# A change to a kernel

A Trainium2 kernel in raw Bass. Each change is traced through the code before it is run; then its result is given, and at the end why.

## The inputs

The reference program's inputs, by name, type and shape:

~~~text
x: float32 [4, 256, 256]
ctx_1024: float32 [4, 256, 128]
L0_xattn_in_proj_w: float32 [256, 128]
L0_xattn_conv_w: float32 [256, 4]
L0_xattn_conv_b: float32 [256]
L0_xattn_x_proj_w: float32 [40, 256]
L0_xattn_dt_proj_w: float32 [256, 8]
L0_xattn_dt_proj_b: float32 [256]
L0_xattn_A_log: float32 [256, 16]
L0_xattn_D: float32 [256]
L0_ffn_w1: float32 [1024, 256]
L0_ffn_g1: float32 [256]
L0_ffn_w2: float32 [1024, 256]
L0_ffn_g2: float32 [256]
L0_ffn_w3: float32 [256, 1024]
L0_ffn_g3: float32 [1024]
~~~

## The kernel

This version passes the check below. Parts that the changes do not touch are left out, as marked.

~~~python
from contextlib import ExitStack
import numpy as np
import concourse.bass as bass
from concourse import mybir
ALU = mybir.AluOpType
ACT = mybir.ActivationFunctionType
AX = mybir.AxisListType.X
F32 = mybir.dt.float32
BF16 = mybir.dt.bfloat16
P = 128
B, L, DM, DI, DS, DC, DR = 4, 256, 128, 256, 16, 4, 8
D, H = 256, 1024
T = B * L
HALF = T // 2
NE = DI // P
NK = L // P
PAIRS = DS // 2
SPLIT = 3
QUAD = 32
DT_ROW = SPLIT * QUAD
XP = DT_ROW + DR
MAGIC = 12582912.0
LN_EPS, RMS_EPS, AMAX_MIN, QMAX = 1e-5, 1e-8, 1e-4, 127.0
C_CONVW, C_CONVB, C_DTB, C_ALOG, C_D, C_END = 0, 8, 10, 12, 44, 46
SLOTS = 14
BANK_B, BANK_C, BANK_Y, BANK_T, BANK_GATE, BANK_UP, BANK_OUT = 0, 2, 3, 4, 5, 6, 7
def build(nc, params, ctx_t, in_w, xproj_w, dt_w, x, w1, w2, w3, g12, g3, out):
    with ExitStack() as stack:
        def sb(name, shape, dt=F32):
            return stack.enter_context(nc.sbuf_tensor(name, shape, dt))
        def sem(name):
            return stack.enter_context(nc.semaphore(name))
        ps = stack.enter_context(nc.psum_tensor("ps", [P, 8, 512], F32))
        prm = sb("prm", [P, C_END])
        ctx_sb = sb("ctx_sb", [P, T])
        inw = sb("inw", [P, DI])
        xpw = sb("xpw", [P, NE, XP])
        dtw = sb("dtw", [P, DI])
        xin = sb("xin", [P, B, NK, D])
        wraw = sb("wraw", [P, 3, 2048])
        wq = sb("wq", [P, 3, 2048], BF16)
# ... lines 42 to 46 left out
        ones = sb("ones", [P, P])
        negm = sb("negm", [P, 1])
        rhalf = sb("rhalf", [P, 8])
        aneg = sb("aneg", [P, NE, DS])
        dhalf = sb("dhalf", [P, NE])
        xc = sb("xc", [P, NE, T])
        tmp = sb("tmp", [P, NE, T])
        u2 = sb("u2", [P, NE, T])
        ex = sb("ex", [P, NE, T])
        lo = sb("lo", [P, NE, T])
        pos = sb("pos", [P, NE, T])
        delta = sb("delta", [P, NE, T])
        du = sb("du", [P, NE, T])
        xd = sb("xd", [XP, T])
        parts = sb("parts", [DT_ROW, T], BF16)
        rest = sb("rest", [DT_ROW, 2, HALF])
        mid = sb("mid", [DT_ROW, 2, HALF], BF16)
        decay = sb("decay", [P, 2, 2, NE, L])
        bu = sb("bu", [P, 2, 2, NE, L])
        state = sb("state", [P, 2, 2, NE, L])
        hc = sb("hc", [P, 2, 2, NE, L])
        crow = sb("crow", [P, 2, 2, L])
        zhalf = sb("zhalf", [P, 8, L])
        zst = sb("zst", [P, 8, 6])
        zmv = sb("zmv", [P, 8, 2])
        zr = sb("zr", [P, 8])
        zb = sb("zb", [P, 8])
        wsum = sb("wsum", [P, 3])
        ws = sb("ws", [P, 8, 3])
        x1 = sb("x1", [P, 2, NK, D])
# ... lines 77 to 91 left out
        hsq = sb("hsq", [P, H], BF16)
# ... lines 93 to 102 left out
        sz = ex[:].rearrange("p e (c l) -> p (e c) l", l=L)
        tq = xc[:, 0, :].rearrange("p (k g d) -> p k g d", k=NK, g=2)
        xm = xc[:, 1, 0:NK * D].rearrange("p (k d) -> p k d", d=D)
        yd = ctx_sb[:, 0:NE * L].rearrange("p (e l) -> p e l", l=L)
# ... lines 107 to 113 stand in the diff
        wabs_done wtotal_done ws_step winv_done wln_in wln_done wat_done wtanh_done wq_done
        bcast_b bcast_c decay_done bmul_done scan_done crow_done hc_done y_done
        gate_add gate_done yt_done x1_done st_done mv_done vs_done rr_done xm_done centred amax_done am_done
        rcp_done fq_done c1_done cc_step cc_done tq_done tqt_done xq_done ab_done gtanh_done pm_done hid_done
        ssq_done hg_done ms_done r3_done rr3_done amax3_done am3_done rcp3_done f3_done hq_done hqt_ps
        hqt_done o_done out_done""".split()
# ... lines 120 to 122 left out
        def hidden_banks(b, hh):
            if b == B - 1:
                return (BANK_C, BANK_Y) if hh else (BANK_B, BANK_B + 1)
            return (BANK_T, BANK_OUT) if hh else (BANK_GATE, BANK_UP)
        def input_bank(b, k):
            return BANK_GATE if k and b < B - 1 else BANK_T
        def turned_banks(b, k):
# ... lines 130 to 156 stand in the diff
            for n, w in enumerate((w1, w2, w3)):
                sp.dma_start(wraw[:, n, :].rearrange("p (k o) -> p k o", o=w.shape[1]),
                             w.rearrange("(k p) o -> p k o", p=P)).then_inc(s["ld_w"], 16)
            sp.dma_start(g12b[:], g12.partition_broadcast(P)).then_inc(s["ld_g"], 16)
            sp.dma_start(g3b[:], g3.partition_broadcast(P)).then_inc(s["ld_g"], 16)
            for b in range(B):
                for k in range(NK):
                    sp.wait_ge(s["out_done"], NK * b + k + 1)
                    sp.dma_start(out[b, k * P:(k + 1) * P, :], ob[:, k, :]).then_inc(stored[k], 16)
            for k in range(NK):
# ... lines 167 to 193 stand in the diff
                    pe.wait_ge(s["bmul_done"], g - 1)
                if g == 2 * PAIRS:
                    pe.wait_ge(s["split1_done"], 1)
                for n in range(2):
                    last = pe.matmul(ps[:, BANK_B + g % 2, n * L:(n + 1) * L], sel[:, 2 * j + n, :],
                                     parts[:, b * L:(b + 1) * L], start=True, stop=True)
                last.then_inc(s["bcast_b"], 1)
            def spread_c(g):
                b, j = divmod(g, PAIRS)
                if g:
                    pe.wait_ge(s["crow_done"], g)
                for n in range(2):
                    last = pe.matmul(ps[:, BANK_C, n * L:(n + 1) * L], sel[:, DS + 2 * j + n, :],
                                     parts[:, b * L:(b + 1) * L], start=True, stop=True)
                last.then_inc(s["bcast_c"], 1)
            def sum_states(g):
                b, j = divmod(g, PAIRS)
                pe.wait_ge(s["hc_done"], g + 1)
                if j == 0 and b:
                    pe.wait_ge(s["gate_add"], b)
                for n in range(2):
                    last = pe.matmul(ps[:, BANK_Y, :], ident[:], hc[:, g % 2, n].rearrange("p e l -> p (e l)"),
                                     start=j == 0 and n == 0, stop=j == PAIRS - 1 and n == 1)
                last.then_inc(s["y_done"], 1)
            def gate_up(b, k, hh):
# ... lines 219 to 222 left out
                if b == B - 1:
                    pe.wait_ge(s["bmul_done"], B * PAIRS)
                    pe.wait_ge(s["crow_done"], B * PAIRS)
# ... lines 226 to 230 left out
                for g, bank in enumerate(hidden_banks(b, hh)):
                    for kt in range(2):
                        last = pe.matmul(ps[:, bank, :], xq[:, k, 2 * g + kt, :],
                                         wq[:, g, kt * H + hh * 512:kt * H + hh * 512 + 512],
                                         start=kt == 0, stop=kt == 1)
                last.then_inc(s["ab_done"], 1)
            def turn_hidden(b, k):
# ... lines 238 to 242 left out
                for r, bank in enumerate(turned_banks(b, k)):
                    for c in range(4):
                        at = (4 * r + c) * P
                        last = pe.transpose(ps[:, bank, c * P:(c + 1) * P], hg[:, k, at:at + P], ident[:])
                    last.then_inc(s["hqt_ps"], 1)
            def down(b, k):
# ... lines 249 to 253 left out
                for c in range(8):
                    last = pe.matmul(ps[:, out_bank(b, k), 0:D], hqt[:, k, c, :],
                                     wq[:, 2, c * D:(c + 1) * D], start=c == 0, stop=c == 7)
                last.then_inc(s["o_done"], 1)
# ... lines 258 to 263 stand in the diff
                        last = pe.transpose(ps[:, BANK_T, k * D + e * P:k * D + (e + 1) * P],
                                            yd[:, e, k * P:(k + 1) * P], ident[:])
                last.then_inc(s["yt_done"], 1)
            def turn_input(b, k):
                pe.wait_ge(s["tq_done"], NK * b + k + 1)
# ... lines 269 to 274 stand in the diff
                    pe.wait_ge(s["xq_done"], NK * b + k)
                for c in range(4):
# ... lines 277 to 282 stand in the diff
                if slot == 3:
                    for k in range(NK):
                        turn_input(b, k)
                if slot == 4 and b == 0:
                    pe.wait_ge(s["wq_done"], 3)
# ... lines 288 to 292 left out
                    down(b, 0)
                if slot == 10:
                    turn_hidden(b, 1)
                if slot == 11:
# ... lines 297 to 307 stand in the diff
                    spread_b(g + 3)
# ... lines 309 to 314 stand in the diff
                    ffn(b - 1, j)
            turn_gated(B - 1)
            turn_input(B - 1, 0)
            turn_hidden(B - 2, 0)
# ... lines 319 to 328 left out
            turn_hidden(B - 1, 1)
            down(B - 1, 1)
        @block.scalar
        def _(act):
# ... lines 333 to 379 stand in the diff
                    act.wait_ge(s["aneg_done"], 1)
                    act.wait_ge(s["consts"], 3)
                if j == 0 and b in (0, 2):
                    act.wait_ge(s["delta_done"], b // 2 + 1)
                if g >= 2:
                    act.wait_ge(s["scan_done"], g - 1)
                for n in range(2):
                    for e in range(NE):
                        last = act.activation(decay[:, g % 2, n, e, 1:L], delta[:, e, b * L + 1:(b + 1) * L],
                                              ACT.Exp, scale=aneg[:, e, 2 * j + n:2 * j + n + 1])
                last.then_inc(s["decay_done"], 1)
            def copy_c(g):
                act.wait_ge(s["bcast_c"], g + 1)
                if g >= 2:
                    act.wait_ge(s["hc_done"], g - 1)
                act.activation(crow[:, g % 2].rearrange("p n l -> p (n l)"), ps[:, BANK_C, :], ACT.Copy
                               ).then_inc(s["crow_done"], 1)
            def gate_tanh(b, k, hh):
# ... lines 398 to 403 left out
                act.activation(gt[:, m % 2, :], ps[:, hidden_banks(b, hh)[0], :], ACT.Tanh, scale=c1[:, k:k + 1]
                               ).then_inc(s["gtanh_done"], 1)
            def square(b, k):
# ... lines 407 to 412 left out
                act.activation(hsq[:], hb[:, k, :], ACT.Square, scale=float(H) ** -0.5,
                               accum_out=ssq[:, k:k + 1]).then_inc(s["ssq_done"], 1)
            def copy_hq(b, k):
                i = NK * b + k
                for r, bank in enumerate(turned_banks(b, k)):
# ... lines 418 to 420 left out
                    act.activation(hqt[:, k, 4 * r:4 * r + 4, :].rearrange("p c t -> p (c t)"), ps[:, bank, :],
                                   ACT.Identity, bias=negm[:, 0:1]).then_inc(s["hqt_done"], 1)
            def subtract_mean(b):
# ... lines 424 to 426 left out
                for k in range(NK):
                    last = act.activation(xm[:, k, :], x1[:, b % 2, k, :], ACT.Identity,
                                          bias=mv[:, k, 0:1], scale=-1.0)
                last.then_inc(s["xm_done"], 1)
            def copy_input(b, k):
# ... lines 432 to 434 left out
                act.activation(xq[:, k].rearrange("p c t -> p (c t)"), ps[:, input_bank(b, k), :],
                               ACT.Identity, bias=negm[:, 0:1]).then_inc(s["xq_done"], 1)
# ... lines 437 to 451 left out
            for g in range(B * PAIRS):
                b, j = divmod(g, PAIRS)
                if b >= 2:
                    ffn(b - 2, j + PAIRS)
                if b:
                    ffn(b - 1, j)
# ... lines 458 to 474 stand in the diff
            square(B - 2, 0)
            gate_tanh(B - 2, 1, 1)
            square(B - 2, 1)
# ... lines 478 to 490 left out
        def _(pool):
            pool.memset(ident[:], 0.0).then_inc(s["eye_ready"], 1)
            pool.memset(eye[:], 0.0).then_inc(s["eye_ready"], 1)
            pool.memset(ones[:], 1.0).then_inc(s["consts"], 1)
            pool.memset(decay[:, :, :, :, 0:1], 0.0).then_inc(s["consts"], 1)
            pool.wait_ge(s["eye_ready"], 2)
            pool.affine_select(out=ident[:], in_=ident[:], compare_op=ALU.not_equal, fill=1.0, base=0,
                               pattern=[[-1, P]], channel_multiplier=1).then_inc(s["consts"], 1)
            for q in range(SPLIT):
                pool.wait_ge(s["eye_ready"], 2 + q)
                pool.affine_select(out=eye[:], in_=eye[:], compare_op=ALU.not_equal, fill=1.0,
                                   base=-QUAD * q, pattern=[[-1, QUAD]], channel_multiplier=1
                                   ).then_inc(s["eye_ready"], 1)
# ... lines 504 to 511 stand in the diff
            pool.wait_ge(s["zscale_step"], 3)
            pool.tensor_scalar(zr[:], zb[:], 0.5, None, ALU.mult).then_inc(s["zscale_step"], 1)
            pool.wait_ge(s["zscale_step"], 4)
            pool.tensor_tensor(zb[:], zr[:], zmv[:, :, 0], ALU.mult).then_inc(s["zscale_step"], 1)
# ... lines 516 to 535 stand in the diff
                if g >= 2:
                    pool.wait_ge(s["y_done"], g - 1)
                pool.tensor_tensor(hc[:, g % 2], state[:, g % 2],
                                   crow[:, g % 2].unsqueeze(2).broadcast_to([P, 2, NE, L]), ALU.mult
                                   ).then_inc(s["hc_done"], 1)
            def hidden_g(b, k, hh):
                i = NK * b + k
                part = slice(hh * 512, (hh + 1) * 512)
# ... lines 544 to 548 left out
            def hidden_rms(b, k):
                i = NK * b + k
                kk = slice(k, k + 1)
                pool.wait_ge(s["ssq_done"], i + 1)
                pool.wait_ge(s["cc_done"], i + 1)
                pool.tensor_scalar(ms[:, kk], ssq[:, kk], ccsq[:, kk], RMS_EPS, ALU.mult, ALU.add
                                   ).then_inc(s["ms_done"], 1)
                pool.wait_ge(s["ms_done"], i + 1)
                pool.tensor_tensor(r3[:, kk], ms[:, kk], rhalf[:, 0:1], ALU.pow).then_inc(s["r3_done"], 1)
                pool.wait_ge(s["r3_done"], i + 1)
                pool.tensor_tensor(rr3[:, kk], r3[:, kk], cc[:, kk], ALU.mult).then_inc(s["rr3_done"], 1)
            def norm_scale(b, tiles):
                n, before = count(b, tiles)
                pool.wait_ge(s["mv_done"], n)
                pool.tensor_scalar(vs[:, tiles], mv[:, tiles, 1], 1.0 + RMS_EPS, LN_EPS * RMS_EPS, ALU.mult,
                                   ALU.add).then_inc(s["vs_done"], n - before)
                pool.wait_ge(s["vs_done"], n)
                pool.tensor_tensor(rr[:, tiles], vs[:, tiles], rhalf[:, tiles], ALU.pow
                                   ).then_inc(s["rr_done"], n - before)
            def dequant_scale(b, tiles):
                n, before = count(b, tiles)
                pool.wait_ge(s["c1_done"], n)
                pool.tensor_scalar(c2[:, tiles], am[:, tiles, 1], ws[:, 7, 1:2], None, ALU.mult
# ... lines 572 to 589 left out
            def centred(b):
                pool.wait_ge(s["xm_done"], b + 1)
                if b == 0:
                    pool.wait_ge(s["ld_g"], 32)
                else:
                    pool.wait_ge(s["tqt_done"], NK * b)
                pool.tensor_tensor(tq, xm.unsqueeze(2).broadcast_to([P, NK, 2, D]),
                                   g12b[:].unsqueeze(1).broadcast_to([P, NK, 2, D]), ALU.mult
                                   ).then_inc(s["centred"], NK)
            for g in range(B * PAIRS):
                b, j = divmod(g, PAIRS)
# ... lines 601 to 606 stand in the diff
                    ffn(b - 1, j)
            hidden_g(B - 2, 1, 0)
            hidden_rms(B - 2, 0)
            hidden_g(B - 2, 1, 1)
            norm_scale(B - 1, slice(0, 1))
            hidden_rms(B - 2, 1)
            dequant_scale(B - 1, slice(0, 1))
            norm_scale(B - 1, slice(1, 2))
            dequant_scale(B - 1, slice(1, 2))
            hidden_g(B - 1, 0, 0)
            hidden_g(B - 1, 0, 1)
            hidden_rms(B - 1, 0)
            hidden_g(B - 1, 1, 0)
            hidden_g(B - 1, 1, 1)
# ... lines 621 to 644 stand in the diff
            dve.memset(negm[:], -MAGIC)
            dve.wait_ge(s["ld_x"], 16)
            rows = xin[:].rearrange("p b k d -> p (b k) d")
            for i in range(8):
                dve.bn_stats(zst[:, i, :], rows[:, i, :]).then_inc(s["zst_done"], 1)
            for i in range(8):
# ... lines 651 to 684 stand in the diff
                dve.wait_ge(s["q_done"], 2 * (h + 1))
                dve.tensor_tensor(delta[:, :, half], tmp[:, :, half], pos[:, :, half], ALU.add
                                  ).then_inc(s["delta_done"], 1)
                dve.wait_ge(s["delta_done"], h + 1)
                dve.scalar_tensor_tensor(out=du[:, :, half], in0=u2[:, :, half], scalar=0.5,
                                         in1=delta[:, :, half], op0=ALU.mult, op1=ALU.mult
                                         ).then_inc(s["du_done"], 1)
            softplus(0)
            def times_b(g):
                b, j = divmod(g, PAIRS)
# ... lines 695 to 699 left out
                row = ps[:, BANK_B + g % 2, :].rearrange("p (n l) -> p n l", l=L)
                dve.tensor_tensor(bu[:, g % 2], row.unsqueeze(2).broadcast_to([P, 2, NE, L]),
                                  du[:, :, b * L:(b + 1) * L].unsqueeze(1).broadcast_to([P, 2, NE, L]),
                                  ALU.mult).then_inc(s["bmul_done"], 1)
            def scan(g):
                dve.wait_ge(s["decay_done"], g + 1)
                dve.wait_ge(s["bmul_done"], g + 1)
                if g >= 2:
                    dve.wait_ge(s["hc_done"], g - 1)
                dve.tensor_tensor_scan(state[:, g % 2].rearrange("p n e l -> p (n e l)"),
                                       decay[:, g % 2].rearrange("p n e l -> p (n e l)"),
                                       bu[:, g % 2].rearrange("p n e l -> p (n e l)"), 0.0,
                                       ALU.mult, ALU.add).then_inc(s["scan_done"], 1)
            def hidden(b, k, hh):
# ... lines 714 to 717 left out
                dve.scalar_tensor_tensor(out=pm[:], in0=gt[:, m % 2, :], scalar=1.0,
                                         in1=ps[:, hidden_banks(b, hh)[0], :], op0=ALU.add, op1=ALU.mult).then_inc(s["pm_done"], 1)
# ... lines 720 to 723 left out
                dve.tensor_tensor(hb[:, k, hh * 512:(hh + 1) * 512], pm[:],
                                  ps[:, hidden_banks(b, hh)[1], :], ALU.mult
# ... lines 726 to 731 left out
            def hidden_quant(b, k):
# ... lines 733 to 739 left out
                dve.reciprocal(rcp3[:, kk], am3[:, kk]).then_inc(s["rcp3_done"], 1)
# ... lines 741 to 747 left out
            def result(b, k):
# ... lines 749 to 752 left out
                dve.scalar_tensor_tensor(out=ob[:, k, :], in0=ps[:, out_bank(b, k), 0:D],
                                         scalar=so[:, k:k + 1], in1=x1[:, b % 2, k, :], op0=ALU.mult, op1=ALU.add).then_inc(s["out_done"], 1)
            def gate(b):
                dve.wait_ge(s["y_done"], PAIRS * (b + 1))
                if b:
                    dve.wait_ge(s["yt_done"], b)
                for e in range(NE):
                    last = dve.scalar_tensor_tensor(
                        out=yd[:, e, :], in0=u2[:, e, b * L:(b + 1) * L], scalar=dhalf[:, e:e + 1],
                        in1=ps[:, BANK_Y, e * L:(e + 1) * L], op0=ALU.mult, op1=ALU.add)
                last.then_inc(s["gate_add"], 1)
                dve.wait_ge(s["gate_add"], b + 1)
                dve.wait_ge(s["sz_done"], 2 * (b + 1))
                dve.tensor_tensor(yd, yd, sz[:, 2 * b:2 * b + 2, :], ALU.mult).then_inc(s["gate_done"], 1)
            def add_x(b):
                dve.wait_ge(s["yt_done"], b + 1)
                dve.tensor_tensor(x1[:, b % 2].rearrange("p k d -> p (k d)"), ps[:, BANK_T, :],
                                  xin[:, b].rearrange("p k d -> p (k d)"), ALU.add).then_inc(s["x1_done"], 1)
# ... lines 771 to 778 left out
            def centre(b, tiles):
                n, before = count(b, tiles)
                dve.wait_ge(s["mv_done"], n)
                for k in range(NK)[tiles]:
                    for g in range(2):
                        last = dve.scalar_tensor_tensor(out=tq[:, k, g, :], in0=x1[:, b % 2, k, :],
                                                        scalar=mv[:, k, 0:1], in1=g12b[:, g, :],
                                                        op0=ALU.subtract, op1=ALU.mult)
                last.then_inc(s["centred"], n - before)
            def input_quant(b, tiles):
# ... lines 789 to 798 left out
                dve.reciprocal(rcp[:, tiles], am[:, tiles]).then_inc(s["rcp_done"], n - before)
                dve.wait_ge(s["wat_done"], 1)
                dve.tensor_scalar(c1[:, tiles], am[:, tiles, 0], ws[:, 7, 0:1], None, ALU.mult
                                  ).then_inc(s["c1_done"], n - before)
                dve.wait_ge(s["rcp_done"], n)
                dve.scalar_tensor_tensor(out=fq[:, tiles], in0=rcp[:, tiles],
                                         scalar=QMAX if b == B - 1 else -QMAX,
# ... lines 806 to 808 left out
                for k in range(NK)[tiles]:
                    for g in range(2):
                        last = dve.tensor_scalar(tq[:, k, g, :], tq[:, k, g, :], fq[:, k, g:g + 1], MAGIC,
                                                 ALU.mult, ALU.add)
                    last.then_inc(s["tq_done"], 1)
            def ffn(b, slot):
# ... lines 815 to 828 left out
                    hidden_max(b, 1)
                if slot == 11:
                    hidden_quant(b, 1)
# ... lines 832 to 863 stand in the diff
                    ffn(b - 1, j)
            hidden(B - 2, 1, 0)
            hidden_max(B - 2, 0)
# ... lines 867 to 869 left out
            stats(B - 1, slice(0, 1))
            centre(B - 1, slice(0, 1))
            input_quant(B - 1, slice(0, 1))
            hidden_quant(B - 2, 0)
            hidden_max(B - 2, 1)
            stats(B - 1, slice(1, 2))
            centre(B - 1, slice(1, 2))
            input_quant(B - 1, slice(1, 2))
# ... lines 878 to 890 left out
def kernel(x, ctx_1024, L0_xattn_in_proj_w, L0_xattn_conv_w, L0_xattn_conv_b, L0_xattn_x_proj_w,
# ... lines 892 to 895 left out
    def halves(a):
        a = np.asarray(a).reshape(NE, P, -1)
        return a.transpose(1, 0, 2).reshape(P, -1)
    xw = np.asarray(L0_xattn_x_proj_w).T
    arrays = {
        "params": np.concatenate([halves(L0_xattn_conv_w), halves(L0_xattn_conv_b), halves(L0_xattn_dt_proj_b),
                                  halves(L0_xattn_A_log), halves(L0_xattn_D)], axis=1),
        "ctx_t": np.asarray(ctx_1024).reshape(T, DM).T,
# ... lines 904 to 920 left out
~~~

## The check

Each version is built for the chip and then run in the instruction-level simulator with its race detector on. The run must end, and the outputs must be finite and agree with the reference within bounds. A version can fail by a data race, a semaphore race, a deadlock, NaN or inf, wrong values, a read of memory that it has not written, or a refusal by the build. The simulator fills memory that was never written with NaN and refuses most reads of bytes that still belong to an earlier tile.

## Change 1, to the kernel above

~~~diff
--- before.py
+++ after.py
@@ -107,7 +107,7 @@
         ob = ctx_sb[:, NE * L:NE * L + NK * D].rearrange("p (k d) -> p k d", d=D)
         hb = tmp
         hg = lo
-        names = """ld_params ld_ctx ld_proj ld_x ld_w ld_g consts eye_ready sel_ready proj_done conv_init
+        names = """ld_params ld_in ld_ctx0 ld_ctx1 ld_proj ld_x ld_w ld_g consts eye_ready sel_ready proj_done conv_init
         conv_tap u_tanh u_done xdbl_done xd_done split_step split_done split1_step split1_done q_done dtpre_done abs_done softplus_exp
         relu_done lo_step lo_done ln_done delta_step delta_done du_done alog_exp aneg_done
         zst_done zmv_done zscale_step zscale_done zhalf_done ztanh_done sz_done
@@ -130,27 +130,39 @@
             return (BANK_B, BANK_B + 1) if k and b == B - 1 else (BANK_GATE, BANK_UP)
         def out_bank(b, k):
             return BANK_T if k and b == B - 1 else BANK_OUT
+        PROJ_BANK = (0, 1, BANK_GATE, BANK_UP)
+        DT_BANK = (BANK_C, BANK_Y, BANK_GATE, BANK_UP)
+        XP_BANK = (BANK_T, BANK_OUT)
         BOTH = slice(0, NK)
         def count(b, tiles):
             return NK * b + tiles.stop, NK * b + tiles.start
-        def split(eng, h, step, done):
+        def split(eng, h, step, done, stages=range(5)):
             half = slice(h * HALF, (h + 1) * HALF)
-            eng.wait_ge(s["xd_done"], h + 1)
-            eng.tensor_copy(parts[:, half], xd[0:DT_ROW, half]).then_inc(step, 1)
-            eng.wait_ge(step, 1)
-            eng.tensor_tensor(rest[:, h], xd[0:DT_ROW, half], parts[:, half], ALU.subtract).then_inc(step, 1)
-            eng.wait_ge(step, 2)
-            eng.tensor_copy(mid[:, h], rest[:, h]).then_inc(step, 1)
-            eng.wait_ge(step, 3)
-            eng.tensor_copy(parts[QUAD:2 * QUAD, half], mid[QUAD:2 * QUAD, h]).then_inc(step, 1)
-            eng.wait_ge(step, 4)
-            eng.tensor_tensor(parts[2 * QUAD:3 * QUAD, half], rest[2 * QUAD:3 * QUAD, h],
-                              mid[2 * QUAD:3 * QUAD, h], ALU.subtract).then_inc(done, 1)
+            for stage in stages:
+                if stage == 0:
+                    eng.wait_ge(s["xd_done"], h + 1)
+                    eng.tensor_copy(parts[:, half], xd[0:DT_ROW, half]).then_inc(step, 1)
+                if stage == 1:
+                    eng.wait_ge(step, 1)
+                    eng.tensor_tensor(rest[:, h], xd[0:DT_ROW, half], parts[:, half], ALU.subtract
+                                      ).then_inc(step, 1)
+                if stage == 2:
+                    eng.wait_ge(step, 2)
+                    eng.tensor_copy(mid[:, h], rest[:, h]).then_inc(step, 1)
+                if stage == 3:
+                    eng.wait_ge(step, 3)
+                    eng.tensor_copy(parts[QUAD:2 * QUAD, half], mid[QUAD:2 * QUAD, h]).then_inc(step, 1)
+                if stage == 4:
+                    eng.wait_ge(step, 4)
+                    eng.tensor_tensor(parts[2 * QUAD:3 * QUAD, half], rest[2 * QUAD:3 * QUAD, h],
+                                      mid[2 * QUAD:3 * QUAD, h], ALU.subtract).then_inc(done, 1)
         @block.sync
         def _(sp):
             sp.dma_start(prm[:], params).then_inc(s["ld_params"], 16)
-            sp.dma_start(inw[:], in_w).then_inc(s["ld_ctx"], 16)
-            sp.dma_start(ctx_sb[:], ctx_t).then_inc(s["ld_ctx"], 16)
+            sp.dma_start(inw[:], in_w).then_inc(s["ld_in"], 16)
+            for h in range(2):
+                half = slice(h * HALF, (h + 1) * HALF)
+                sp.dma_start(ctx_sb[:, half], ctx_t[:, half]).then_inc(s[f"ld_ctx{h}"], 16)
             sp.dma_start(xpw[:], xproj_w.rearrange("(e p) r -> p e r", p=P)).then_inc(s["ld_proj"], 16)
             sp.dma_start(dtw[DT_ROW:XP, :], dt_w).then_inc(s["ld_proj"], 16)
             sp.dma_start(xin[:], x.rearrange("b (k p) d -> p b k d", p=P)).then_inc(s["ld_x"], 16)
@@ -167,27 +179,29 @@
                 sp.wait_ge(stored[k], 16 * B)
         @block.tensor
         def _(pe):
-            pe.wait_ge(s["ld_ctx"], 32)
+            pe.wait_ge(s["ld_in"], 16)
             for h in range(2):
+                pe.wait_ge(s[f"ld_ctx{h}"], 16)
                 for e in range(NE):
-                    pe.matmul(ps[:, 2 * h + e, :], inw[:, e * P:(e + 1) * P], ctx_sb[:, h * HALF:(h + 1) * HALF],
-                              start=True, stop=True).then_inc(s["proj_done"], 1)
-            pe.wait_ge(s["ld_proj"], 32)
-            for h in range(2):
+                    pe.matmul(ps[:, PROJ_BANK[2 * h + e], :], inw[:, e * P:(e + 1) * P],
+                              ctx_sb[:, h * HALF:(h + 1) * HALF], start=True, stop=True).then_inc(s["proj_done"], 1)
+            def x_proj(h):
                 pe.wait_ge(s["u_done"], NE * (h + 1))
                 for e in range(NE):
-                    last = pe.matmul(ps[0:XP, 4 + h, :], xpw[:, e, :], u2[:, e, h * HALF:(h + 1) * HALF],
+                    last = pe.matmul(ps[0:XP, XP_BANK[h], :], xpw[:, e, :], u2[:, e, h * HALF:(h + 1) * HALF],
                                      start=e == 0, stop=e == NE - 1)
                 last.then_inc(s["xdbl_done"], 1)
-            for h in range(2):
+            def dt_proj(h):
                 pe.wait_ge(s["xd_done"], h + 1)
+                pe.wait_ge(s["conv_tap"], 6 * (h + 1))
                 for e in range(NE):
-                    pe.matmul(ps[:, 2 * h + e, :], dtw[DT_ROW:XP, e * P:(e + 1) * P],
+                    pe.matmul(ps[:, DT_BANK[2 * h + e], :], dtw[DT_ROW:XP, e * P:(e + 1) * P],
                               xd[DT_ROW:XP, h * HALF:(h + 1) * HALF], start=True, stop=True
                               ).then_inc(s["dtpre_done"], 1)
-            pe.wait_ge(s["wabs_done"], 3)
-            pe.wait_ge(s["consts"], 3)
-            pe.matmul(ps[:, 6, 0:3], ones[:], wsum[:], start=True, stop=True).then_inc(s["wtotal_done"], 1)
+            pe.wait_ge(s["ld_proj"], 32)
+            x_proj(0)
+            dt_proj(0)
+            x_proj(1)
             def spread_b(g):
                 b, j = divmod(g, PAIRS)
                 if g >= 2:
@@ -258,6 +272,8 @@
             def turn_gated(b):
                 if b:
                     pe.wait_ge(s["hid_done"], 2 * NK * b)
+                else:
+                    pe.wait_ge(s["winv_done"], 1)
                 pe.wait_ge(s["gate_done"], b + 1)
                 for k in range(NK):
                     for e in range(NE):
@@ -269,6 +285,8 @@
                 if input_bank(b, k) == BANK_GATE:
                     if b:
                         pe.wait_ge(s["hqt_done"], 2 * NK * b)
+                    else:
+                        pe.wait_ge(s["relu_done"], 4)
                 elif k == 0:
                     pe.wait_ge(s["x1_done"], b + 1)
                 else:
@@ -277,6 +295,12 @@
                     last = pe.transpose(ps[:, input_bank(b, k), c * P:(c + 1) * P],
                                         tq[:, k, c // 2, (c % 2) * P:(c % 2) * P + P], ident[:])
                 last.then_inc(s["tqt_done"], 1)
+            def early(g):
+                if g == 2:
+                    pe.wait_ge(s["wabs_done"], 3)
+                    pe.wait_ge(s["consts"], 3)
+                    pe.matmul(ps[:, BANK_T, 0:3], ones[:], wsum[:], start=True, stop=True
+                              ).then_inc(s["wtotal_done"], 1)
             def ffn(b, slot):
                 if slot == 0:
                     turn_gated(b)
@@ -297,11 +321,12 @@
                     down(b, 1)
             pe.wait_ge(s["sel_ready"], 1)
             pe.wait_ge(s["split_done"], 1)
-            pe.wait_ge(s["relu_done"], 4)
-            for g in range(3):
-                spread_b(g)
-                if g == 0:
-                    spread_c(g)
+            spread_b(0)
+            spread_b(1)
+            pe.wait_ge(s["relu_done"], 2)
+            spread_c(0)
+            dt_proj(1)
+            spread_b(2)
             for g in range(B * PAIRS):
                 b, j = divmod(g, PAIRS)
                 if g + 3 < B * PAIRS:
@@ -309,6 +334,8 @@
                 if g + 1 < B * PAIRS:
                     spread_c(g + 1)
                 sum_states(g)
+                if g < 2 * PAIRS:
+                    early(g)
                 if b >= 2:
                     ffn(b - 2, j + PAIRS)
                 if b:
@@ -333,47 +360,76 @@
             act.wait_ge(s["ld_params"], 16)
             act.activation(aneg[:].rearrange("p e n -> p (e n)"), prm[:, C_ALOG:C_D], ACT.Exp
                            ).then_inc(s["alog_exp"], 1)
-            for h in range(2):
+            def conv_now(h):
                 for e in range(NE):
                     act.wait_ge(s["proj_done"], 2 * h + e + 1)
-                    act.activation(xc[:, e, h * HALF:(h + 1) * HALF], ps[:, 2 * h + e, :], ACT.Identity,
+                    act.activation(xc[:, e, h * HALF:(h + 1) * HALF], ps[:, PROJ_BANK[2 * h + e], :], ACT.Identity,
                                    bias=prm[:, C_CONVB + e:C_CONVB + e + 1],
                                    scale=prm[:, C_CONVW + 4 * e + 3:C_CONVW + 4 * e + 4]).then_inc(s["conv_init"], 1)
-            for h in range(2):
+            def conv_tanh(h):
                 for e in range(NE):
-                    act.wait_ge(s["conv_tap"], 3 * (2 * h + e + 1))
+                    act.wait_ge(s["conv_tap"], 6 * h + 4 + e + 1)
                     act.activation(tmp[:, e, h * HALF:(h + 1) * HALF], xc[:, e, h * HALF:(h + 1) * HALF],
                                    ACT.Tanh, scale=0.5).then_inc(s["u_tanh"], 1)
             def sum_abs(n):
                 act.wait_ge(s["ld_w"], 48)
                 act.activation(wq[:, n, :], wraw[:, n, :], ACT.Abs, accum_out=wsum[:, n:n + 1]
                                ).then_inc(s["wabs_done"], 1)
-            sum_abs(0)
-            sum_abs(1)
-            for h in range(2):
+            def copy_xd(h):
                 act.wait_ge(s["xdbl_done"], h + 1)
-                act.activation(xd[:, h * HALF:(h + 1) * HALF], ps[0:XP, 4 + h, :], ACT.Copy, scale=0.5
+                act.activation(xd[:, h * HALF:(h + 1) * HALF], ps[0:XP, XP_BANK[h], :], ACT.Copy, scale=0.5
                                ).then_inc(s["xd_done"], 1)
-                if h == 0:
-                    sum_abs(2)
-            act.wait_ge(s["u_done"], 4)
-            for i in range(4):
-                h, e = divmod(i, 2)
+            def softplus_exp(h, e):
+                i = 2 * h + e
+                act.wait_ge(s["u_done"], i + 1)
                 act.wait_ge(s["dtpre_done"], i + 1)
                 half = slice(h * HALF, (h + 1) * HALF)
-                act.activation(tmp[:, e, half], ps[:, i, :], ACT.Abs,
+                act.activation(tmp[:, e, half], ps[:, DT_BANK[i], :], ACT.Abs,
                                bias=prm[:, C_DTB + e:C_DTB + e + 1]).then_inc(s["abs_done"], 1)
-                act.activation(pos[:, e, half], ps[:, i, :], ACT.Relu,
+                act.activation(pos[:, e, half], ps[:, DT_BANK[i], :], ACT.Relu,
                                bias=prm[:, C_DTB + e:C_DTB + e + 1]).then_inc(s["relu_done"], 1)
                 act.wait_ge(s["abs_done"], i + 1)
                 act.activation(ex[:, e, half], tmp[:, e, half], ACT.Exp, scale=-1.0
                                ).then_inc(s["softplus_exp"], 1)
-            act.wait_ge(s["softplus_exp"], 4)
-            for h in range(2):
+            def softplus_ln(h):
+                act.wait_ge(s["softplus_exp"], NE * (h + 1))
                 act.activation(tmp[:, :, h * HALF:(h + 1) * HALF], ex[:, :, h * HALF:(h + 1) * HALF], ACT.Ln,
                                bias=1.0).then_inc(s["ln_done"], 1)
-            act.wait_ge(s["wln_in"], 1)
-            act.activation(ws[:, 4, :], ws[:, 3, :], ACT.Ln).then_inc(s["wln_done"], 1)
+            conv_now(0)
+            conv_now(1)
+            conv_tanh(0)
+            sum_abs(0)
+            copy_xd(0)
+            conv_tanh(1)
+            softplus_exp(0, 0)
+            softplus_exp(0, 1)
+            softplus_ln(0)
+            copy_xd(1)
+            def z_tanh(i):
+                act.wait_ge(s["zscale_done"], 1)
+                act.wait_ge(s["lo_done"], 4 if i >= 2 else 2)
+                act.wait_ge(s["ln_done"], 2 if i >= 2 else 1)
+                act.activation(sz[:, i, :], xin[:].rearrange("p b k d -> p (b k) d")[:, i, :], ACT.Tanh,
+                               bias=zb[:, i:i + 1], scale=zr[:, i:i + 1]).then_inc(s["ztanh_done"], 1)
+            def w_tanh(n):
+                act.wait_ge(s["winv_done"], 1)
+                act.activation(wraw[:, n, :], wraw[:, n, :], ACT.Tanh, scale=ws[:, 1, n:n + 1]
+                               ).then_inc(s["wtanh_done"], 1)
+            def early(g):
+                if g in (0, 1):
+                    sum_abs(g + 1)
+                if g in (2, 3):
+                    softplus_exp(1, g - 2)
+                if g in (4, 5):
+                    z_tanh(g - 4)
+                if g in (5, 6, 7):
+                    w_tanh(g - 5)
+                if g == 8:
+                    softplus_ln(1)
+                    act.wait_ge(s["wln_in"], 1)
+                    act.activation(ws[:, 4, :], ws[:, 3, :], ACT.Ln).then_inc(s["wln_done"], 1)
+                if 10 <= g <= 15:
+                    z_tanh(g - 8)
             def decays(g):
                 b, j = divmod(g, PAIRS)
                 if g == 0:
@@ -458,17 +514,8 @@
                 if g:
                     copy_c(g - 1)
                 decays(g)
-                if b == 0:
-                    if j == 0:
-                        act.wait_ge(s["zscale_done"], 1)
-                        act.wait_ge(s["lo_done"], 4)
-                    act.activation(sz[:, j, :], xin[:].rearrange("p b k d -> p (b k) d")[:, j, :], ACT.Tanh,
-                                   bias=zb[:, j:j + 1], scale=zr[:, j:j + 1]).then_inc(s["ztanh_done"], 1)
-                    if 1 <= j <= 3:
-                        if j == 1:
-                            act.wait_ge(s["winv_done"], 1)
-                        act.activation(wraw[:, j - 1, :], wraw[:, j - 1, :], ACT.Tanh,
-                                       scale=ws[:, 1, j - 1:j]).then_inc(s["wtanh_done"], 1)
+                if g < 2 * PAIRS:
+                    early(g)
             copy_c(B * PAIRS - 1)
             gate_tanh(B - 2, 0, 1)
             gate_tanh(B - 2, 1, 0)
@@ -504,8 +551,17 @@
             pool.wait_ge(s["eye_ready"], 2 + SPLIT)
             pool.tensor_copy(sel[:], eye[:].unsqueeze(2).broadcast_to([DT_ROW, QUAD, P])
                              ).then_inc(s["sel_ready"], 1)
+            pool.memset(rhalf[:], -0.5).then_inc(s["zscale_step"], 1)
+            def add_lost(i):
+                h, e = divmod(i, 2)
+                half = slice(h * HALF, (h + 1) * HALF)
+                pool.wait_ge(s["lo_done"], i + 1)
+                pool.wait_ge(s["relu_done"], i + 1)
+                pool.tensor_tensor(pos[:, e, half], pos[:, e, half], lo[:, e, half], ALU.subtract
+                                   ).then_inc(s["q_done"], 1)
+            add_lost(0)
+            add_lost(1)
             pool.wait_ge(s["zmv_done"], 8)
-            pool.memset(rhalf[:], -0.5).then_inc(s["zscale_step"], 1)
             pool.tensor_scalar(zr[:], zmv[:, :, 1], LN_EPS, None, ALU.add).then_inc(s["zscale_step"], 1)
             pool.wait_ge(s["zscale_step"], 2)
             pool.tensor_tensor(zb[:], zr[:], rhalf[:], ALU.pow).then_inc(s["zscale_step"], 1)
@@ -516,20 +572,23 @@
             pool.wait_ge(s["zscale_step"], 5)
             pool.tensor_scalar(zb[:], zb[:], -1.0, None, ALU.mult).then_inc(s["zscale_done"], 1)
             pool.wait_ge(s["zscale_done"], 1)
-            for i in range(8):
+            def z_half(i):
                 pool.tensor_scalar(zhalf[:, i, :], xin[:].rearrange("p b k d -> p (b k) d")[:, i, :],
                                    zr[:, i:i + 1], zb[:, i:i + 1], ALU.mult, ALU.add
                                    ).then_inc(s["zhalf_done"], 1)
-            for i in range(4):
-                h, e = divmod(i, 2)
-                half = slice(h * HALF, (h + 1) * HALF)
-                pool.wait_ge(s["lo_done"], i + 1)
-                pool.wait_ge(s["relu_done"], i + 1)
-                pool.tensor_tensor(pos[:, e, half], pos[:, e, half], lo[:, e, half], ALU.subtract
-                                   ).then_inc(s["q_done"], 1)
-                if i == 1:
-                    split(pool, 1, s["split1_step"], s["split1_done"])
+            def early(g):
+                if g in (2, 3):
+                    z_half(g - 2)
+                if g in (4, 5, 6):
+                    split(pool, 1, s["split1_step"], s["split1_done"], [g - 4])
+                if g == 7:
+                    pool.wait_ge(s["hc_done"], g + 1)
+                    split(pool, 1, s["split1_step"], s["split1_done"], [3, 4])
                     pool.wait_ge(s["split1_done"], 1)
+                if g in (5, 6):
+                    add_lost(g - 3)
+                if 9 <= g <= 14:
+                    z_half(g - 7)
             def times_c(g):
                 pool.wait_ge(s["scan_done"], g + 1)
                 pool.wait_ge(s["crow_done"], g + 1)
@@ -601,6 +660,8 @@
                 if b and j == 3:
                     centred(b - 1)
                 times_c(g)
+                if g < 2 * PAIRS:
+                    early(g)
                 if b >= 2:
                     ffn(b - 2, j + PAIRS)
                 if b:
@@ -621,24 +682,37 @@
             hidden_rms(B - 1, 1)
         @block.vector
         def _(dve):
-            for i in range(4):
-                h, e = divmod(i, 2)
-                dve.wait_ge(s["conv_init"], i + 1)
-                acc = xc[:, e, h * HALF:(h + 1) * HALF].rearrange("p (b l) -> p b l", l=L)
-                src = ps[:, i, :].rearrange("p (b l) -> p b l", l=L)
+            def conv(h):
                 for back in range(1, DC):
-                    w = C_CONVW + DC * e + DC - 1 - back
-                    if back > 1:
-                        dve.wait_ge(s["conv_tap"], 3 * i + back - 1)
-                    dve.scalar_tensor_tensor(out=acc[:, :, back:L], in0=src[:, :, 0:L - back],
-                                             scalar=prm[:, w:w + 1], in1=acc[:, :, back:L], op0=ALU.mult,
-                                             op1=ALU.add).then_inc(s["conv_tap"], 1)
-            for i in range(4):
+                    for e in range(NE):
+                        if back == 1:
+                            dve.wait_ge(s["conv_init"], 2 * h + e + 1)
+                        else:
+                            dve.wait_ge(s["conv_tap"], 6 * h + 2 * (back - 2) + e + 1)
+                        acc = xc[:, e, h * HALF:(h + 1) * HALF].rearrange("p (b l) -> p b l", l=L)
+                        src = ps[:, PROJ_BANK[2 * h + e], :].rearrange("p (b l) -> p b l", l=L)
+                        w = C_CONVW + DC * e + DC - 1 - back
+                        dve.scalar_tensor_tensor(out=acc[:, :, back:L], in0=src[:, :, 0:L - back],
+                                                 scalar=prm[:, w:w + 1], in1=acc[:, :, back:L], op0=ALU.mult,
+                                                 op1=ALU.add).then_inc(s["conv_tap"], 1)
+            def silu(h):
+                for e in range(NE):
+                    half = slice(h * HALF, (h + 1) * HALF)
+                    dve.wait_ge(s["u_tanh"], 2 * h + e + 1)
+                    dve.scalar_tensor_tensor(out=u2[:, e, half], in0=tmp[:, e, half], scalar=1.0,
+                                             in1=xc[:, e, half], op0=ALU.add, op1=ALU.mult).then_inc(s["u_done"], 1)
+            def lost(i):
                 h, e = divmod(i, 2)
                 half = slice(h * HALF, (h + 1) * HALF)
-                dve.wait_ge(s["u_tanh"], i + 1)
-                dve.scalar_tensor_tensor(out=u2[:, e, half], in0=tmp[:, e, half], scalar=1.0,
-                                         in1=xc[:, e, half], op0=ALU.add, op1=ALU.mult).then_inc(s["u_done"], 1)
+                dve.wait_ge(s["softplus_exp"], i + 1)
+                dve.tensor_scalar(lo[:, e, half], ex[:, e, half], 1.0, None, ALU.add).then_inc(s["lo_step"], 1)
+                dve.wait_ge(s["lo_step"], i + 1)
+                dve.scalar_tensor_tensor(out=lo[:, e, half], in0=lo[:, e, half], scalar=-1.0,
+                                         in1=ex[:, e, half], op0=ALU.add, op1=ALU.subtract
+                                         ).then_inc(s["lo_done"], 1)
+            conv(0)
+            silu(0)
+            conv(1)
             dve.wait_ge(s["alog_exp"], 1)
             dve.tensor_scalar(aneg[:], aneg[:], -1.0, None, ALU.mult).then_inc(s["aneg_done"], 1)
             dve.tensor_scalar(dhalf[:], prm[:, C_D:C_END], 0.5, None, ALU.mult)
@@ -651,34 +725,29 @@
                 dve.wait_ge(s["zst_done"], i + 1)
                 dve.bn_aggr(zmv[:, i, :], zst[:, i, :]).then_inc(s["zmv_done"], 1)
             split(dve, 0, s["split_step"], s["split_done"])
-            for i in range(4):
-                h, e = divmod(i, 2)
-                half = slice(h * HALF, (h + 1) * HALF)
-                dve.wait_ge(s["softplus_exp"], i + 1)
-                dve.tensor_scalar(lo[:, e, half], ex[:, e, half], 1.0, None, ALU.add).then_inc(s["lo_step"], 1)
-                dve.wait_ge(s["lo_step"], i + 1)
-                dve.scalar_tensor_tensor(out=lo[:, e, half], in0=lo[:, e, half], scalar=-1.0,
-                                         in1=ex[:, e, half], op0=ALU.add, op1=ALU.subtract
-                                         ).then_inc(s["lo_done"], 1)
-            dve.wait_ge(s["wtotal_done"], 1)
-            dve.tensor_scalar(ws[:, 0, :], ps[:, 6, 0:3], 1.0 / (H * D), None, ALU.mult).then_inc(s["ws_step"], 1)
-            dve.wait_ge(s["ws_step"], 1)
-            dve.tensor_scalar(ws[:, 5, :], ws[:, 0, :], RMS_EPS, None, ALU.add).then_inc(s["ws_step"], 1)
-            dve.tensor_scalar(ws[:, 2, :], ws[:, 0, :], -1.0, 1.0, ALU.mult, ALU.add).then_inc(s["ws_step"], 1)
-            dve.wait_ge(s["ws_step"], 3)
-            dve.reciprocal(ws[:, 1, :], ws[:, 5, :]).then_inc(s["winv_done"], 1)
-            dve.reciprocal(ws[:, 6, :], ws[:, 2, :]).then_inc(s["ws_step"], 1)
-            dve.wait_ge(s["ws_step"], 4)
-            dve.scalar_tensor_tensor(out=ws[:, 2, :], in0=ws[:, 0, :], scalar=2.0, in1=ws[:, 6, :],
-                                     op0=ALU.mult, op1=ALU.mult).then_inc(s["ws_step"], 1)
-            dve.wait_ge(s["ws_step"], 5)
-            dve.tensor_scalar(ws[:, 3, :], ws[:, 2, :], 1.0, None, ALU.add).then_inc(s["wln_in"], 1)
-            dve.wait_ge(s["wln_in"], 1)
-            dve.scalar_tensor_tensor(out=ws[:, 5, :], in0=ws[:, 3, :], scalar=-1.0, in1=ws[:, 2, :],
-                                     op0=ALU.add, op1=ALU.subtract).then_inc(s["ws_step"], 1)
-            dve.reciprocal(ws[:, 6, :], ws[:, 3, :]).then_inc(s["ws_step"], 1)
-            dve.wait_ge(s["ws_step"], 7)
-            dve.tensor_tensor(ws[:, 5, :], ws[:, 5, :], ws[:, 6, :], ALU.mult).then_inc(s["ws_step"], 1)
+            silu(1)
+            lost(0)
+            lost(1)
+            def weight_scalars():
+                dve.wait_ge(s["wtotal_done"], 1)
+                dve.tensor_scalar(ws[:, 0, :], ps[:, BANK_T, 0:3], 1.0 / (H * D), None, ALU.mult).then_inc(s["ws_step"], 1)
+                dve.wait_ge(s["ws_step"], 1)
+                dve.tensor_scalar(ws[:, 5, :], ws[:, 0, :], RMS_EPS, None, ALU.add).then_inc(s["ws_step"], 1)
+                dve.tensor_scalar(ws[:, 2, :], ws[:, 0, :], -1.0, 1.0, ALU.mult, ALU.add).then_inc(s["ws_step"], 1)
+                dve.wait_ge(s["ws_step"], 3)
+                dve.reciprocal(ws[:, 1, :], ws[:, 5, :]).then_inc(s["winv_done"], 1)
+                dve.reciprocal(ws[:, 6, :], ws[:, 2, :]).then_inc(s["ws_step"], 1)
+                dve.wait_ge(s["ws_step"], 4)
+                dve.scalar_tensor_tensor(out=ws[:, 2, :], in0=ws[:, 0, :], scalar=2.0, in1=ws[:, 6, :],
+                                         op0=ALU.mult, op1=ALU.mult).then_inc(s["ws_step"], 1)
+                dve.wait_ge(s["ws_step"], 5)
+                dve.tensor_scalar(ws[:, 3, :], ws[:, 2, :], 1.0, None, ALU.add).then_inc(s["wln_in"], 1)
+                dve.wait_ge(s["wln_in"], 1)
+                dve.scalar_tensor_tensor(out=ws[:, 5, :], in0=ws[:, 3, :], scalar=-1.0, in1=ws[:, 2, :],
+                                         op0=ALU.add, op1=ALU.subtract).then_inc(s["ws_step"], 1)
+                dve.reciprocal(ws[:, 6, :], ws[:, 3, :]).then_inc(s["ws_step"], 1)
+                dve.wait_ge(s["ws_step"], 7)
+                dve.tensor_tensor(ws[:, 5, :], ws[:, 5, :], ws[:, 6, :], ALU.mult).then_inc(s["ws_step"], 1)
             def softplus(h):
                 half = slice(h * HALF, (h + 1) * HALF)
                 dve.wait_ge(s["ln_done"], h + 1)
@@ -832,32 +901,42 @@
                     result(b, 0)
                 if slot == 13:
                     result(b, 1)
+            def z_silu(i):
+                dve.wait_ge(s["ztanh_done"], i + 1)
+                dve.wait_ge(s["zhalf_done"], i + 1)
+                dve.scalar_tensor_tensor(out=sz[:, i, :], in0=sz[:, i, :], scalar=1.0, in1=zhalf[:, i, :],
+                                         op0=ALU.add, op1=ALU.mult).then_inc(s["sz_done"], 1)
+            def early(g):
+                if g in (3, 4):
+                    lost(g - 1)
+                if g == 4:
+                    weight_scalars()
+                if g in (5, 6):
+                    z_silu(g - 5)
+                if g in (6, 7, 8):
+                    n = g - 6
+                    dve.wait_ge(s["wtanh_done"], n + 1)
+                    dve.tensor_scalar(wq[:, n, :], wraw[:, n, :], MAGIC, MAGIC, ALU.add,
+                                      ALU.subtract).then_inc(s["wq_done"], 1)
+                if g == 9:
+                    softplus(1)
+                if g == 10:
+                    dve.wait_ge(s["wln_done"], 1)
+                    dve.wait_ge(s["ws_step"], 8)
+                    dve.tensor_tensor(ws[:, 6, :], ws[:, 4, :], ws[:, 5, :], ALU.subtract).then_inc(s["ws_step"], 1)
+                    dve.wait_ge(s["ws_step"], 9)
+                    dve.tensor_scalar(ws[:, 7, 1:3], ws[:, 6, 1:3], 0.5 / QMAX, None, ALU.mult)
+                    dve.tensor_scalar(ws[:, 7, 0:1], ws[:, 6, 0:1], 0.25 / QMAX, None, ALU.mult).then_inc(s["wat_done"], 1)
+                if 11 <= g <= 16:
+                    z_silu(g - 9)
             times_b(0)
             for g in range(B * PAIRS):
                 b, j = divmod(g, PAIRS)
                 if g + 1 < B * PAIRS:
                     times_b(g + 1)
                 scan(g)
-                if 1 <= g <= 8:
-                    i = g - 1
-                    dve.wait_ge(s["ztanh_done"], i + 1)
-                    dve.wait_ge(s["zhalf_done"], i + 1)
-                    dve.scalar_tensor_tensor(out=sz[:, i, :], in0=sz[:, i, :], scalar=1.0, in1=zhalf[:, i, :],
-                                             op0=ALU.add, op1=ALU.mult).then_inc(s["sz_done"], 1)
-                if g == 0:
-                    softplus(1)
-                if g == 1:
-                    dve.wait_ge(s["wln_done"], 1)
-                    dve.wait_ge(s["ws_step"], 8)
-                    dve.tensor_tensor(ws[:, 6, :], ws[:, 4, :], ws[:, 5, :], ALU.subtract).then_inc(s["ws_step"], 1)
-                    dve.wait_ge(s["ws_step"], 9)
-                    dve.tensor_scalar(ws[:, 7, 1:3], ws[:, 6, 1:3], 0.5 / QMAX, None, ALU.mult)
-                    dve.tensor_scalar(ws[:, 7, 0:1], ws[:, 6, 0:1], 0.25 / QMAX, None, ALU.mult).then_inc(s["wat_done"], 1)
-                if b == 0:
-                    if 3 <= j <= 5:
-                        dve.wait_ge(s["wtanh_done"], j - 2)
-                        dve.tensor_scalar(wq[:, j - 3, :], wraw[:, j - 3, :], MAGIC, MAGIC, ALU.add,
-                                          ALU.subtract).then_inc(s["wq_done"], 1)
+                if g < 3 * PAIRS:
+                    early(g)
                 if b >= 2:
                     ffn(b - 2, j + PAIRS)
                 if b:
~~~

### Trace

1. Hunks in order.
 - names: `ld_ctx` becomes `ld_in`, `ld_ctx0`, `ld_ctx1`.
 - Bank tables: PROJ_BANK (0,1,5,6), DT_BANK (2,3,5,6), XP_BANK (4,7). `split` gains stages.
 - Sync: ctx arrives in two DMAs.
 - PE prologue: per-half projection, `x_proj`, `dt_proj`; `wtotal` moves to bank 4 in `early(2)`. `turn_gated` and `turn_input` gain waits. `relu_done` 4 becomes 2 before `spread_c(0)`.
 - ACT: prologue split by half; `sum_abs(1)`, `sum_abs(2)`, second-half softplus and Ln move into the scan loop, and `z_tanh` and `w_tanh` are rescheduled within it.
 - Pool: `add_lost`, `z_half` and split 1 are spread over the loop.
 - DVE: conv taps interleaved; `lost`, `weight_scalars`, `z_silu`, wq and `softplus(1)` move into `early`.

2. Loads. `ld_in` reaches 16 from one DMA, and each ctx half has its own semaphore waited at 16 before its matmuls. The Trainium skill's DMA page says only the full 16 means the data landed and warns about two DMAs sharing a count; here no count is shared. Closed.

3. Conv counts. DVE increments `conv_tap` in the order back, then e: h=0 gives 1..6, h=1 gives 7..12. The wait `6 * h + 2 * (back - 2) + e + 1` gives 1,2 for back 2 and 3,4 for back 3; at h=1 it gives 7,8,9,10. Each names the previous tap of the same e. `conv_tanh` waits 5,6 and 11,12, the last taps. `conv_init` 1..4 orders ACT's read of each PROJ bank before DVE's read of it. These counts hold.

4. Banks in the prologue. Can a bank be rewritten while read?
 - Banks 2,3: `dt_proj(0)` is their first use. `spread_c(0)` (bank 2) and `sum_states(0)` (bank 3) come after `relu_done` 2. Abs precedes Relu on ACT, and the skill's PSUM page gives ACT a strict FIFO, so both reads have ended.
 - Banks 0,1: `spread_b(0)` and `spread_b(1)` follow `dt_proj(0)`, which waited `conv_tap` 6, the last DVE read there.
 - Banks 5,6: `dt_proj(1)` waits `conv_tap` 12.
 - Bank 4: `x_proj(0)` is read by `copy_xd(0)`; `dt_proj(0)` waited `xd_done` 1, before `early(2)` writes wtotal there.
 - Bank 7: `dt_proj(1)` waited `xd_done` 2, well before FFN use.
 No collision appears.

5. Banks at the FFN's start, g=8 to 11. `turn_gated(0)` writes bank 4 after `winv_done` 1. DVE's only read of wtotal writes `ws[:, 0, :]`, which precedes the reciprocal through `ws_step`; the read is finished. `turn_input(0, 1)` writes bank 5 after `relu_done` 4, which also covers bank 6 for the later `gate_up`, since PE is in order. Closed by those two added waits.

6. Does `sz`, a view of `ex`, overwrite live exponentials? Chunks of 256: 0,1 are e0 half 0; 2,3 are e0 half 1; 4,5 are e1 half 0; 6,7 are e1 half 1. `z_tanh(0)`, `z_tanh(1)` wait `lo_done` 2 and `ln_done` 1: both readers of half 0 have ended. Chunks 2..7 wait `lo_done` 4 and `ln_done` 2. `z_silu` at g=5,6 writes chunks 0,1 while `softplus_ln(1)` at g=8 reads half 1 only. Disjoint.

7. `tmp`, `pos`, `lo`. `softplus_exp(h,e)` waits `u_done` 2h+e+1, so silu has read that quarter of `tmp` before Abs replaces it. `softplus_ln(h)` waits `softplus_exp` 2(h+1) before replacing `tmp`. `add_lost(i)` waits `lo_done` and `relu_done` i+1. `softplus(1)` runs at DVE g=9, `ln_done` 2 coming from ACT g=8 and `q_done` 4 from Pool g=6. The FFN's `hb = tmp` is written by DVE after that, because hidden work follows the gate of slot 1 and `turn_input` of slot 3 (g=11).

8. Is half 1 of delta ready? Batches 2,3 start at g=16: `decays(16)` waits `delta_done` 2, and `times_b(16)` is issued at DVE g=15, after `softplus(1)` on the same queue. The waits at its head are left out.

9. Split 1. Pool runs stages 0,1,2 at g=4,5,6 and stages 3,4 at g=7. `step` goes 1,2,3,4, each awaited by the next stage. `hc_done` 8 at g=7 is produced by `times_c(7)` just above, so no hang. `spread_b(16)` at PE g=13 waits `split1_done`; `spread_c(16)` follows on PE. Stage 0 writes columns 512..1023 of `parts`, and the PE reads before g=16 use columns below 512. Closed.

10. Deadlock in the prologue. DVE: conv(0), silu(0), conv(1), split 0, silu(1). silu(0) needs `conv_tanh(0)`, which ACT issues after both conv_now calls, which need only projections. `copy_xd(0)` needs `x_proj(0)`, needing `u_done` 2: available. Split 0 needs `xd_done` 1. `x_proj(1)` needs `u_done` 4 from silu(1), and `conv_tanh(1)` is already past. `add_lost(0)`, `add_lost(1)` on Pool need lost(0), lost(1), which need no Pool output. `softplus(0)` then gets `q_done` 2. No cycle.

11. Deadlock in the loop. DVE `early(4)` needs PE `early(2)`; PE g=2 needs `bmul_done` 4 (DVE g=3) and `hc_done` 3, whose crow comes from ACT g=3. ACT's `early(2)` needs `dtpre_done` 3 from `dt_proj(1)`, before PE's loop. ACT `early(5)` needs `winv_done` from DVE g=4. DVE `early(6)`, `early(7)`, `early(8)` need `wtanh_done` 1,2,3 from ACT g=5,6,7. DVE `early(11)`..`early(16)` need ACT g one earlier and `z_half` from Pool two earlier. `scan(g)` already needs ACT's `decays(g)`, issued after the earlier `early(g-1)`, and `hc_done` g-1 from `times_c(g-2)`, straight after which Pool runs its early step. So no new backward edge arises.

12. Consumers of moved values. `gate(0)` at g=9 needs `sz_done` 2, given at g=6; `gate(1)` at g=17 needs 4, given at g=12. `wq_done` 3 arrives at g=8, before slot 4 at g=12. `ws_step` counts 8 inside `weight_scalars`, and `early(10)` waits 8 then 9. `wat_done` at g=10 precedes slot 4's use at g=12. `zscale_step`: memset and the first scalar give 2 before the wait of 2. All agree.

13. Operands: Pool touches only SBUF; no new PSUM read is on Pool. The moved forms keep their shapes. No left-out line is known to name `ld_ctx`.

14. Weighing: no fault was found in banks, aliases, counts or cycles. The riskiest new access is wtotal in bank 4, with DVE's read before `turn_gated(0)`; `pe.wait_ge(s["winv_done"], 1)` closes it. The forecast is a pass, with left-out FFN waits as the residue.

Verdict before the run: it passes the check (chance of passing: 86 in 100).

### Result

The version passed the check.

## Why change 1 passed

A near version failed with a data race:

~~~text
RaceCondition: Serialization hazard (Pool instruction with Q7 core 2 reading SBUF partitions 32-47 then Pool instruction with Q7 core 0 reading SBUF partitions 32-47): the earlier instruction is Pool instruction #37 and engine Pool is only synchronized with Pool instructions through #35 when the current instruction issues; two Q7 cores both reading, or both writing, the same 16 SBUF partitions at the same time can corrupt data and hang the Pool engine (seen on trn2 hardware). Make the Pool engine wait for the earlier instruction's completion before it issues the current one.
Earlier instruction:
[cut]
~~~

From that version to this one:

~~~diff
--- before.py
+++ after.py
@@ -580,6 +580,10 @@
                 if g in (2, 3):
                     z_half(g - 2)
-                if 4 <= g <= 8:
+                if g in (4, 5, 6):
                     split(pool, 1, s["split1_step"], s["split1_done"], [g - 4])
+                if g == 7:
+                    pool.wait_ge(s["hc_done"], g + 1)
+                    split(pool, 1, s["split1_step"], s["split1_done"], [3, 4])
+                    pool.wait_ge(s["split1_done"], 1)
                 if g in (5, 6):
                     add_lost(g - 3)
~~~

The riskiest place is the Pool's split of half 1. Stages 3 and 4 take operands that start at partition 32 (`parts[QUAD:2 * QUAD, half]`) and 64, while every neighbour on that engine starts at 0. The message's rule decides the case: two Q7 cores must not both read, or both write, the same 16 partitions at once, and with cores counted from the operand's start, core 0 of a start-32 instruction meets core 2 of a start-0 one on partitions 32-47.

In this version stage 3 follows `pool.wait_ge(s["hc_done"], g + 1)`, which waits for `times_c(7)`, the instruction just before it. Stage 4 waits `step` 4, and `pool.wait_ge(s["split1_done"], 1)` holds back `times_c(8)` until stage 4 has ended.

The near version ran `if 4 <= g <= 8:` with one stage per trip, so stage 3 at g=7 came right after `times_c(7)`, with only `step` 3 (stage 2, at g=6) awaited. The message fits: instruction #37 is two past the last synchronized, #35, and the later instruction's core 0 starts at 32. With stage 2, the last one awaited, as #35, `add_lost(3)` is #36 and `times_c(7)` is #37, so the pair is `times_c(7)` against stage 3; the message's listing is cut.

On a chip. No chip run of this version is shown, and a pass in the simulator leaves that open.

The trace in hindsight. The forecast was right, but the deciding risk was not tested. Step 9 read `hc_done` 8 at g=7 only as a possible hang ("produced by `times_c(7)` just above, so no hang") and closed on counts; that wait is what orders the start-0 instruction before the start-32 one. Step 13 looked at Pool for PSUM only, and step 14 named bank 4 as the riskiest access. One detail of step 11 is false: `bmul_done` 4 comes from `times_b(3)`, which DVE issues at g=2, not g=3; being earlier, it leaves that step's conclusion standing. Steps 8 and 14 rested on left-out waits: the head of `times_b` and the FFN. The pass settles both for the simulator.

To carry over. When a change moves or interleaves Pool instructions whose operands start at different partitions, check that a wait on completion stands between each such neighbouring pair, before and after.
